# A change to a kernel

A Trainium2 kernel in Tile. Each change is traced through the code before it is run; then its result is given, and at the end why.

## The inputs

From the reference program:

~~~python
kernel_name = 'mk_adj_resnorm_d2_adj_128_db3c4a'
def setup_inputs(seed: int = 0):
    np.random.seed(seed)
    _w = jnp.asarray
    def _rec_inputs():
        import jax
        import jax.numpy as jnp
        _gk = jax.random.key(seed)
        x = -0.003407 + 1.001 * jax.random.normal(jax.random.fold_in(_gk, 1), (2708, 128), jnp.float32)
        _a = jax.random.bernoulli(jax.random.fold_in(_gk, 2), 0.0014771, (2708, 2708))
        _a = jnp.logical_or(_a, jnp.swapaxes(_a, -1, -2))
        _a = jnp.logical_or(_a, jnp.eye(2708, dtype=bool))
        _af = _a.astype(jnp.float32)
        _af = _af * jax.random.uniform(jax.random.fold_in(_gk, 3), (2708, 2708), jnp.float32, 0.05, 5.06092)
        adj = _af
        return x, adj
    x, adj = _rec_inputs()
    def _L0_gnn_setup():
        import jax, jax.numpy as jnp
        import numpy as np
        N = 1024
        D = 128
        H = 8
        key = jax.random.key(seed)
        ks = jax.random.split(key, 7)
        s = (D * H) ** (-0.5)
        return {'x': jax.random.normal(ks[0], (N, D), dtype=jnp.float32), 'spatial_encoding': jax.random.normal(ks[1], (N, N), dtype=jnp.float32), 'edge_encoding': jax.random.normal(ks[2], (N, N), dtype=jnp.float32), 'Wq': jax.random.normal(ks[3], (D * H, D), dtype=jnp.float32) * s, 'Wk': jax.random.normal(ks[4], (D * H, D), dtype=jnp.float32) * s, 'Wv': jax.random.normal(ks[5], (D * H, D), dtype=jnp.float32) * s, 'Wo': jax.random.normal(ks[6], (D, D * H), dtype=jnp.float32) * s}
    _L0_gnn_all = _L0_gnn_setup()
    _L0_gnn_in = {k: v for k, v in _L0_gnn_all.items() if k in ('Wq', 'Wk', 'Wv', 'Wo', )}
    del _L0_gnn_all
    def _L1_gnn_setup():
        import jax, jax.numpy as jnp
        import numpy as np
        N = 16384
        DIM_IN = 128
        DIM_OUT = 128
        HIDDEN = (DIM_IN + DIM_OUT) // 2
        def gcn(x, adj, W, b):
            return adj @ (x @ W) + b
        key = jax.random.key(seed)
        ks = jax.random.split(key, 8)
        s_in = 1.0 / np.sqrt(DIM_IN)
        s_h = 1.0 / np.sqrt(HIDDEN)
        return {'x': jax.random.normal(ks[0], (N, DIM_IN), dtype=jnp.float32), 'adj': jax.random.uniform(ks[1], (N, N), dtype=jnp.float32) * (1.0 / N), 'W2': jax.random.uniform(ks[2], (DIM_IN, HIDDEN), minval=-s_in, maxval=s_in, dtype=jnp.float32), 'b2': jnp.zeros((HIDDEN,), dtype=jnp.float32), 'W4': jax.random.uniform(ks[3], (HIDDEN, DIM_OUT), minval=-s_h, maxval=s_h, dtype=jnp.float32), 'b4': jnp.zeros((DIM_OUT,), dtype=jnp.float32), 'res_w': jax.random.uniform(ks[4], (DIM_OUT, HIDDEN), minval=-s_h, maxval=s_h, dtype=jnp.float32), 'res_b': jax.random.uniform(ks[5], (DIM_OUT,), minval=-s_h, maxval=s_h, dtype=jnp.float32)}
    _L1_gnn_all = _L1_gnn_setup()
    _L1_gnn_in = {k: v for k, v in _L1_gnn_all.items() if k in ('W2', 'b2', 'W4', 'b4', 'res_w', 'res_b', )}
    del _L1_gnn_all
    return {
        "x": x,
        "adj": adj,
        "L0_gnn_Wq": _L0_gnn_in["Wq"],
        "L0_gnn_Wk": _L0_gnn_in["Wk"],
        "L0_gnn_Wv": _L0_gnn_in["Wv"],
        "L0_gnn_Wo": _L0_gnn_in["Wo"],
        "L1_gnn_W2": _L1_gnn_in["W2"],
        "L1_gnn_b2": _L1_gnn_in["b2"],
        "L1_gnn_W4": _L1_gnn_in["W4"],
        "L1_gnn_b4": _L1_gnn_in["b4"],
        "L1_gnn_res_w": _L1_gnn_in["res_w"],
        "L1_gnn_res_b": _L1_gnn_in["res_b"],
    }
~~~

## The kernel

This version passes the check below. Parts that the changes do not touch are left out, as marked.

~~~python
from contextlib import ExitStack
import concourse.bass as bass
import concourse.tile as tile
from concourse import mybir
from concourse.bass import ds, ts
from concourse.masks import make_identity
from concourse._compat import with_exitstack
F32 = mybir.dt.float32
F32R = mybir.dt.float32r
I32 = mybir.dt.int32
AF = mybir.ActivationFunctionType
ALU = mybir.AluOpType
AX = mybir.AxisListType
PSUM = bass.MemoryType.PSUM
DRAM = bass.MemoryType.DRAM
P = 128
H = 8
GB = 4
NB = 512
QB = 452
VW = H + 1
SUM_LOW = 1e-6
SUM_HIGH = 1e30
NEAR_LOW = 1e-30
NEAR_HIGH = 1e18
EPS = 1e-5
def chunks(n, w):
    return [(i, min(w, n - i)) for i in range(0, n, w)]
def interleave(plan, blocks, short, amid=(), bufs=4, patience=0.1):
    SCORES, SAME_ROWS, AFTER_SHORT, SHOWN, PRODUCT, SHORT_PRODUCT, AGAIN, ADD, OVERLAP, COPY, MULTIPLY, HOP = (
        0.40, 0.2, 0.31, 0.15, 0.89, 0.96, 0.80, 1.04, 0.03, 0.56, 3.1, 0.12)
    EXP, EXP_ADDED, EXP_TILE = 0.07, 0.14, 0.37
    PROJECT, TAKE, SPLIT = 0.5, 0.36, 1.0
# ... lines 34 to 36 left out
    for i, (pieces, two, _) in enumerate(plan):
# ... lines 38 to 45 left out
    ready, summed, queue, sums, again = {}, {}, [], None, False
# ... lines 47 to 71 left out
        at, what = soon[0] if soon else min(starts)
# ... lines 73 to 82 left out
        again = False
# ... lines 84 to 110 left out
def ends_of(plan, short):
    last = {}
    for i, (pieces, two, _) in enumerate(plan):
        for m in [m for p in pieces for m, _ in p] + [two]:
            last[m] = i
    order = sorted(last, key=lambda m: (last[m], m != short, m))
    return order[0], order[-1]
@with_exitstack
def graph_attention_gcn(ctx: ExitStack, tc: tile.TileContext, x, xT, adj, adjT, adjP,
                        WqT, WkT, WvT, WoT, W2, b2, W4, b4, res_wT, res_b, out):
    nc = tc.nc
    N, D = x.shape
    R = N * D
    NG = D // GB
    MC = chunks(N, P)
    NM = len(MC)
    NBS = chunks(N, NB)
    QBS = chunks(N, QB)
    NU = NM - 1
    SHORT = MC[NU][1]
    assert SHORT <= 32
    TWO_EXP = (2, 3, 5, 8, 10, 12, 14, 17, 20)
    half_scale = 0.5 * D ** -0.5
    const = ctx.enter_context(tc.tile_pool(name="const", bufs=1))
    dram = ctx.enter_context(tc.tile_pool(name="dram", bufs=1, space=DRAM))
    ident = const.tile([P, P], F32, name="ident")
    make_identity(nc, ident)
    qs = dram.tile([4 * H, R], F32, name="qs")
    ks = dram.tile([2 * H, R], F32, name="ks")
    vs = dram.tile([R, H], F32, name="vs")
    os_ = dram.tile([H + 1, R], F32, name="os")
    near_exp = {(b, m): dram.tile([P, QB], F32, name=f"ne{b}_{m}") for b in range(len(QBS)) for m in TWO_EXP}
    ends = const.tile([P, 2, len(QBS) * len(TWO_EXP)], F32, name="ends")
    wo = const.tile([P, H, D], F32, name="wo")
    w2, w4 = (const.tile([P, P], F32, name=f"w{i}") for i in range(2))
    near0 = const.tile([P, N], F32, name="near0")
    ot0 = const.tile([P, H + 1, P], F32, name="ot0")
    x0 = const.tile([P, D], F32, name="x0")
    b2_sb, b4_sb, rb_sb, bias = (const.tile([P, 1], F32, name=f"b{i}") for i in range(4))
# ... lines 150 to 155 left out
    with ExitStack() as s:
        kept = s.enter_context(tc.tile_pool(name="kept", bufs=1))
        raw = s.enter_context(tc.tile_pool(name="raw", bufs=1))
        kpool = s.enter_context(tc.tile_pool(name="kpool", bufs=2))
        qpool = s.enter_context(tc.tile_pool(name="qpool", bufs=2))
        cols = s.enter_context(tc.tile_pool(name="cols", bufs=9))
        twos = s.enter_context(tc.tile_pool(name="twos", bufs=3))
        ecols = s.enter_context(tc.tile_pool(name="ecols", bufs=7))
        k_short = [kept.tile([P, P], F32R, name=f"k_short{i}") for i in range(2)]
        v_short = [kept.tile([P, P], F32, name=f"v_short{i}") for i in range(2)]
        vals = [kept.tile([P, NU, GB * VW], F32, name=f"vals{i}") for i in range(2)]
        v_first = [kept.tile([P, P], F32, name=f"v_first{i}") for i in range(2)]
# ... lines 168 to 178 left out
        for m in range(NU):
            if m not in TWO_EXP:
                pairs += [[(m, 0), (m, 1)], [(m, 2), (m, 3)]]
            elif left_over.index(m) % 2:
                m0 = left_over[left_over.index(m) - 1]
                pairs.append([(m0, 0 if m0 == NU else left_out[m0]), (m, left_out[m])])
        cuts = (0, 4, 6, 9, 12, 15, 19, 22, 26, len(pairs))
        plan = [(pairs[cuts[i] : cuts[i + 1]], m, [j for j in range(GB) if j != left_out[m]])
                for i, m in enumerate(TWO_EXP)]
        assert sum(len(pieces) for pieces, _, _ in plan) == 2 * (NU - len(TWO_EXP)) + 5
        assert max(len(pieces) for pieces, _, _ in plan) <= 4
        first_chunk, last_chunk = ends_of(plan, NU)
        assert NU not in (first_chunk, last_chunk)
        steps = [(g, b, i) for g in range(NG) for b in range(len(QBS)) for i in range(len(plan))]
        def chunks_of(tiles):
            (m, _), (m1, _) = tiles
            return m if m == m1 else (m, m1)
        loads = []
        for g in range(NG):
            for b in range(len(QBS)):
                for pieces, two, _ in plan:
                    for m in [chunks_of(p) for p in pieces] + [-1 - two]:
                        if (g, b, m) not in loads[-3:]:
                            loads.append((g, b, m))
        groups, raw_keys, values, queries, adj_cols, exp_cols, acc = {}, {}, {}, {}, {}, {}, {}
        def load_keys(g, h, queue=nc.sync):
            if h == 0:
                groups[g] = kpool.tile([P, NU, P], F32R, tag="k", name="k"), k_short[g % 2], vals[g % 2], v_short[g % 2]
                raw_keys[g] = raw.tile([P, N], F32R, tag="k_raw", name="k_raw")
            queue.dma_start(raw_keys[g][ds(2 * H * h, 2 * H), :].bitcast(F32), ks[:, ds((GB * g + h // 2) * N, N)])
        def order_keys(g, i, copy=nc.gpsimd.tensor_copy):
            t, (k, kz, _, _) = raw_keys[g], groups[g]
            if i < 8:
                n = P // 8
                copy(k[:, :, ts(i, n)], t[:, ts(i, n * NU)].rearrange("p (q c) -> p c q", c=NU))
            else:
                for j in range(GB):
                    r = ds(32 * j, 32)
                    copy(kz[r, ds(32 * j, SHORT)], t[r, ds(P * NU, SHORT)])
        def load_values(g, j):
            if j == 0:
                values[g] = raw.tile([P, GB, NU * H], F32, tag="v_raw", name="v_raw")
            vz = v_short[g % 2]
            r0 = (GB * g + j) * N
            nc.sync.dma_start(values[g][:, j, :], vs[ds(r0, P * NU), :].rearrange("(p c) e -> p (c e)", c=NU))
            nc.sync.dma_start(vz[ds(32 * j, SHORT), ds(32 * j, H)], vs[ds(r0 + P * NU, SHORT), :])
        def spread_values(g, j):
            to = vals[g % 2].rearrange("p c (j e) -> p j c e", e=VW)
            v = values[g][:, j, :].rearrange("p (c e) -> p c e", e=H)
            nc.gpsimd.tensor_copy(to[:, j, :, :H], v)
            nc.gpsimd.tensor_copy(v_first[g % 2][:, ds(32 * j, H)], v[:, first_chunk, :])
        def load_q(g, b, j, queue=nc.sync):
            n0, nw = QBS[b]
            if j == 0:
                queries[g, b] = qpool.tile([P, QB], F32R, tag="q", name="q")
            queue.dma_start(queries[g, b][ds(32 * j, 32), :nw].bitcast(F32), qs[:, ds((GB * g + j) * N + n0, nw)])
        chunk_rows = adjP.rearrange("(c p) n -> p c n", p=P)
        def load_adj(n, queue=nc.sync):
            g, b, m = loads[n]
            n0, nw = QBS[b]
            if isinstance(m, tuple):
                t = adj_cols[g, b, m] = twos.tile([P, 2, QB], F32, tag="two", name="two")
                x, x1 = ((i + 1) % NM for i in m)
                queue.dma_start(t[:, :, :nw], chunk_rows[:, ds(x, 2, step=x1 - x), ds(n0, nw)])
            elif m < 0 and g > 0:
                t = exp_cols[g, b, -1 - m] = ecols.tile([P, QB], F32, tag="ecol", name="ecol")
                queue.dma_start(t[:, :nw], near_exp[b, -1 - m][:, :nw])
            else:
                t = adj_cols[g, b, m] = cols.tile([P, QB], F32, tag="col", name="col")
                m = -1 - m if m < 0 else m
                queue.dma_start(t[:, :nw], chunk_rows[:, m + 1, ds(n0, nw)])
        ahead = 8
        epool = s.enter_context(tc.tile_pool(name="weights", bufs=5))
        ppool = s.enter_context(tc.tile_pool(name="products", bufs=4))
        opool = s.enter_context(tc.tile_pool(name="sums", bufs=2))
        proj = s.enter_context(tc.tile_pool(name="proj", bufs=1))
        ps = s.enter_context(tc.tile_pool(name="ps_s", bufs=2, space=PSUM))
        pq = s.enter_context(tc.tile_pool(name="ps_q", bufs=1, space=PSUM))
        pa = s.enter_context(tc.tile_pool(name="ps_a", bufs=1, space=PSUM))
        s.enter_context(tc.manual_schedule())
        projections = (WkT, ks), (WqT, qs), (WvT, vs)
        FIRST = 2
        assert GB * N <= P * P
        quarters = [(c, i, h) for c in range(FIRST, NM) for i in range(3) for h in range(4)]
        QW = 2 * P
        given = {}
        def flat(t, n=1):
            t = t.rearrange("p a b -> p (a b)")
            return t if n == 1 else t.rearrange("p (n w) -> p n w", n=n)
        def load_quarter(n):
            c, i, h = quarters[n]
            i0, mi = MC[c]
            if i == h == 0:
                given[c] = proj.tile([P, P], F32, tag="xc", name="xc")
                nc.sync.dma_start(given[c][:, :mi], xT[:, ds(i0, mi)])
            given[c, i, h] = proj.tile([P, QW], F32, tag="wc", name="wc")
            nc.sync.dma_start(given[c, i, h], projections[i][0][:, ts(h, QW)])
        def project(n):
            c, i, h = quarters[n]
            i0, mi = MC[c]
            dst = projections[i][1]
            pp = ps.tile([P, 2, NB], F32, tag="s", name="s")
            nc.tensor.matmul(pp[:mi, 0, :QW], given[c][:, :mi], given.pop((c, i, h)), start=True, stop=True)
            a = proj.tile([P, QW], F32, tag="pa", name="pa")[:mi]
            nc.vector.tensor_scalar_mul(a, pp[:mi, 0, :QW], half_scale if i == 1 else 1.0)
            def load():
                if n + 1 < len(quarters):
                    load_quarter(n + 1)
            if i == 2:
                to = dst.rearrange("(i g) e -> i (g e)", g=P)[ds(i0, mi), ts(h, QW)]
                return [lambda: nc.sync.dma_start(to, a), load]
            o = proj.tile([P, 2, QW], F32R, tag="pr", name="pr")[:mi]
            def split():
                nc.gpsimd.tensor_copy(o[:, 0], a)
                nc.gpsimd.tensor_sub(o[:, 1], a, o[:, 0].bitcast(F32))
            def store(l, at):
                nc.sync.dma_start(dst.rearrange("r (i g) -> i r g", g=P)[ds(i0, mi), ds(H * at + 2 * h, 2)],
                                  o[:, l].bitcast(F32).rearrange("p (e g) -> p e g", g=P))
            def stores(l):
                for at in (2 * l, 2 * l + 1) if i == 1 else (l,):
                    store(l, at)
            return [split, load, lambda: stores(0), lambda: stores(1)]
        first_w = flat(epool.tile([P, 8, QB], F32, tag="e", name="e"))
        first_x = flat(ppool.tile([P, 3, QB], F32, tag="w", name="w"))
        nc.sync.dma_start(first_x[:, : FIRST * P], xT[:, : FIRST * P])
        for i in range(3):
            nc.scalar.dma_start(first_w[:, ds(2 * NB * i, 2 * NB)], projections[i][0])
        for n in range(3):
            load_adj(n, nc.scalar)
        warm = ps.tile([P, 2, NB], F32, tag="s", name="s")
        for _ in range(8):
            nc.tensor.matmul(warm[:, 0, :P], ident, ident, start=True, stop=True)
        def project_all(c, i, o):
            f = half_scale if i == 1 else 1.0
            for h in range(2):
                pp = ps.tile([P, 2, NB], F32, tag="s", name="s")[:, 0]
                nc.tensor.matmul(pp, first_x[:, ts(c, P)], first_w[:, ts(2 * i + h, NB)], start=True, stop=True)
                r = ts(h, NB)
                if i == 2:
                    nc.scalar.copy(o[:, r], pp)
                    continue
                hi, lo = (o[:, ds(2 * NB * l + NB * h, NB)] for l in range(2))
                nc.scalar.mul(hi.bitcast(F32R), pp, f)
                nc.vector.scalar_tensor_tensor(lo.bitcast(F32R), pp, f, hi, ALU.mult, ALU.subtract)
        def put(o, c, i, rows, part=0, queue=nc.sync):
            r0, n = rows
            dst, r = projections[i][1], ds(c * P + r0, n)
            if i == 2:
                queue.dma_start(dst.rearrange("(i g) e -> i (g e)", g=P)[r], o[ds(r0, n), : 2 * NB])
                return
            l = part // 2 if i == 1 else part
            queue.dma_start(dst.rearrange("r (i g) -> i r g", g=P)[r, ts(part, H)],
                            o[ds(r0, n), ts(l, 2 * NB)].rearrange("p (e g) -> p e g", g=P))
        n_near = -(-((GB * N - 1) // P + 1) // 16) * 16
        assert n_near < P
        near_rows, far_rows, whole = (0, n_near), (n_near, P - n_near), (0, P)
        k0, q0 = (flat(epool.tile([P, 8, QB], F32, tag="e", name="e")) for _ in range(2))
        v0 = flat(ppool.tile([P, 3, QB], F32, tag="w", name="w"))
        project_all(0, 0, k0)
        for l in range(2):
            put(k0, 0, 0, near_rows, l)
        project_all(0, 1, q0)
        for part in range(4):
            put(q0, 0, 1, near_rows, part)
        for h in range(8):
            load_keys(0, h, nc.scalar if h in (1, 3) else nc.sync)
        project_all(0, 2, v0)
        put(v0, 0, 2, whole, queue=nc.scalar)
        for j in range(GB):
            load_q(0, 0, j)
        for n in range(3, 5):
            load_adj(n)
        for j in range(GB):
            load_values(0, j)
        for n in range(5, ahead):
            load_adj(n)
        for l in range(2):
            put(k0, 0, 0, far_rows, l)
        for part in range(4):
            put(q0, 0, 1, far_rows, part)
        load_quarter(0)
        k1, v1 = near0, wo.rearrange("g e f -> g (e f)")
        q1 = flat(epool.tile([P, 8, QB], F32, tag="e", name="e"))
        for i, o in enumerate((k1, q1, v1)):
            project_all(1, i, o)
        jobs = [lambda part=part: put(q1, 1, 1, whole, part) for part in range(4)]
        jobs += [lambda l=l: put(k1, 1, 0, whole, l) for l in range(2)]
        jobs += [lambda: put(v1, 1, 2, whole)]
        def order_first(c, copy):
            copy(groups[0][0][:, ds(c, 3), :], raw_keys[0][:, : P * NU].rearrange("p (q c) -> p c q", c=NU)[:, ds(c, 3), :])
        assert NU == 21
        for c, copy in ((0, nc.vector.tensor_copy), (3, nc.scalar.copy), (6, nc.gpsimd.tensor_copy), (9, nc.vector.tensor_copy),
# ... lines 371 to 375 left out
        def first_exp(b, m):
            nw = QBS[b][1]
            t = ecols.tile([P, QB], F32, tag="ecol", name="ecol")
            x = b * len(TWO_EXP) + TWO_EXP.index(m)
            nc.scalar.activation(t[:, :nw], adj_cols[0, b, -1 - m][:, :nw], AF.Exp, scale=2.0,
                                 accum_out=ends[:, 1, x : x + 1])
            nc.sync.dma_start(near_exp[b, m][:, :nw], t[:, :nw])
            exp_cols[0, b, m] = t
        def look_at_near(g, b, m):
            x = TWO_EXP.index(m)
            if (len(TWO_EXP) - 1 - x) // 2 == g - NG + 5:
                nc.vector.tensor_reduce(ends[:, 0, ds(b * len(TWO_EXP) + x, 1)], exp_cols[g, b, m][:, : QBS[b][1]],
                                        AX.X, ALU.min)
        def score(to, g, b, m, j):
            nw = QBS[b][1]
            k, kz, _, _ = groups[g]
            q = queries[g, b][:, :nw]
            if m == NU:
                nc.tensor.matmul(to[:, :nw], kz, q, start=True, stop=True)
            else:
                r = ds(32 * j, 32)
                nc.tensor.matmul(to[:, :nw], k[r, m, :], q[r], start=True, stop=True)
        def add_near(e, st, g, b, tiles, at):
            nw = QBS[b][1]
            m = chunks_of(tiles)
            a = adj_cols[g, b, m]
            a = a[:, :, :nw] if isinstance(m, tuple) else a[:, :nw].unsqueeze(1).to_broadcast([P, 2, nw])
            nc.vector.tensor_add(e[:, ds(at, 2), :nw], st[:, :, :nw], a)
        def add_up(g, b, m, tiles):
            nw = QBS[b][1]
            _, _, v, vz = groups[g]
            if m == first_chunk:
                acc[g, b] = pa.tile([P, NB], F32, tag="acc", name="acc")
# ... lines 409 to 421 left out
        def hand_on(g, b):
            n0, nw = QBS[b]
            o = opool.tile([P, QB], F32, tag="o", name="o")
            nc.vector.tensor_copy(o[:, :nw], acc.pop((g, b))[:, :nw])
            last = (g, b) == (NG - 1, len(QBS) - 1)
            def store(j):
                (nc.gpsimd if last else nc.sync).dma_start(os_[:, ds((GB * g + j) * N + n0, nw)], o[ds(32 * j, H + 1), :nw])
            stores = [lambda j=j: store(j) for j in range(GB)]
            while last and stores:
                stores.pop(0)()
            return stores
# ... lines 433 to 438 left out
        sums = []
        loaded = ahead
        for what, n, c, beside in interleave(plan, len(steps) // len(plan), NU, amid, bufs=5):
# ... lines 442 to 459 left out
            if c == 0:
# ... lines 461 to 479 left out
                e = epool.tile([P, 8, QB], F32, tag="e", name="e")
                sp = pq.tile([P, 3, NB], F32, tag="p", name="p")
                w = ppool.tile([P, 3, QB], F32, tag="w", name="w")
# ... lines 483 to 485 left out
            st = ps.tile([P, 2, NB], F32, tag="s", name="s")
# ... lines 487 to 495 left out
            if c == len(pieces) - 1:
                look_at_near(g, b, two)
                if n == len(steps) - 1:
                    quotient = opool.tile([P, QB], F32, tag="o", name="o")[:, :P]
# ... lines 500 to 505 left out
    keep = ctx.enter_context(tc.tile_pool(name="keep1", bufs=1))
    stat = ctx.enter_context(tc.tile_pool(name="stat", bufs=4))
    rw = keep.tile([P, P], F32, name="rw")
    eps = keep.tile([P, 1], F32, name="eps")
    n_fine = keep.tile([1, 1], I32, name="n_fine")
    def statistics(mv, y, w):
        st = stat.tile([P, nc.vector.BN_STATS_DIM], F32, tag="st", name="st")
        nc.vector.bn_stats(st[:w], y)
        nc.vector.bn_aggr(mv, st[:w])
    def layernorm(to, y, w):
        mv = stat.tile([P, nc.vector.BN_AGGR_DIM], F32, tag="mv", name="mv")
        statistics(mv[:w], y, w)
        sd = stat.tile([P, 1], F32, tag="sd", name="sd")
        nc.scalar.activation(sd[:w], mv[:w, 1:2], AF.Sqrt, bias=eps[:w])
        rs = stat.tile([P, 1], F32, tag="rs", name="rs")
        nc.vector.reciprocal(rs[:w], sd[:w])
        nc.vector.tensor_scalar(to, y, mv[:w, 0:1], rs[:w], ALU.subtract, ALU.mult)
    def finish(s):
        NR = 6
        one = s.enter_context(tc.tile_pool(name="one", bufs=1))
        two = s.enter_context(tc.tile_pool(name="two", bufs=2))
        sb = s.enter_context(tc.tile_pool(name="end", bufs=3))
        rpool = s.enter_context(tc.tile_pool(name="rows", bufs=NR))
        cols = s.enter_context(tc.tile_pool(name="near", bufs=20))
        turned = s.enter_context(tc.tile_pool(name="turned", bufs=1, space=PSUM))
        mixed = s.enter_context(tc.tile_pool(name="mixed", bufs=1, space=PSUM))
        wide = s.enter_context(tc.tile_pool(name="wide", bufs=1, space=PSUM))
        s.enter_context(tc.manual_schedule())
        x1 = one.tile([P, NM, D], F32, name="x1")
        hw = one.tile([P, NM, D], F32, name="hw")
        lhT = one.tile([P, N], F32, name="lhT")
        reach = one.tile([P, 2, NM], F32, name="reach")
        mvs = one.tile([P, NM, nc.vector.BN_AGGR_DIM], F32, name="mvs")
# ... lines 539 to 541 left out
        four = one.tile([P, 4, 32], F32, name="four")
        nc.gpsimd.memset(four, 0.0)
        given, rows, turns, made, near = {0: (ot0, x0)}, {0: near0}, {}, {}, {}
        accs = [wide.tile([P, NB], F32, tag=f"acc{k}", name="acc1") for k in range(len(NBS))]
        short_rounds = [5, 4, 3, 2], [1, 0]
        row_group = {k: r for ks in short_rounds for r, k in enumerate(ks)}
        WIDE = 3 * 32 + SHORT
        def load(c):
            i0, w = MC[c]
            ot = sb.tile([P, H + 1, P], F32, tag="ot", name="ot")
            nc.sync.dma_start(ot[:w], o3[ds(i0, w)])
            xt = sb.tile([P, D], F32, tag="xt", name="xt", bufs=4)
            if w < P:
                nc.gpsimd.memset(xt, 0.0)
            for r in range(1 if w == P else 4):
                nc.sync.dma_start(xt[ds(32 * r, w)], x[ds(i0, w), :])
            given[c] = ot, xt
        def load_rows(m):
            m0, mw = MC[m]
            rows[m] = rpool.tile([P, N], F32, tag="rows", name="rows")
            if mw == P:
                nc.sync.dma_start(rows[m], adjT[ds(m0, mw), :])
            for k, r in row_group.items() if mw < P else ():
                nc.sync.dma_start(rows[m][ds(32 * r, mw), ds(*NBS[k])], adjT[ds(m0, mw), ds(*NBS[k])])
        def divide(c):
            w, ot = MC[c][1], given[c][0] if c else ot0
            if c:
                rd = two.tile([P, P], F32, tag="rd", name="rd")
                nc.vector.reciprocal(rd[:w], ot[:w, H, :])
                nc.vector.tensor_mul(ot[:w, :H, :], ot[:w, :H, :], rd[:w].unsqueeze(1).to_broadcast([w, H, P]))
            for i, op in enumerate((ALU.min, ALU.max)):
                nc.vector.tensor_reduce(reach[:w, i, c : c + 1], ot[:w, H, :], AX.X, op)
        def turn(c, h):
            w, ot = MC[c][1], given[c][0]
            pt = turned.tile([P, 4, P], F32, tag="pt", name="pt")
            for e in range(4):
                nc.tensor.transpose(pt[:, e, :w], ot[:w, 4 * h + e, :], ident[:w, :w])
            turns[c, h] = two.tile([P, 4, P], F32, tag=f"oT{h}", name="oT")
            if w == P:
                nc.scalar.copy(turns[c, h], pt)
            else:
                nc.gpsimd.memset(turns[c, h], 0.0)
                nc.scalar.copy(turns[c, h].rearrange("p e (r i) -> p e r i", r=4)[:, :, :, :w],
                               pt[:, :, :w].unsqueeze(2).to_broadcast([P, 4, 4, w]))
        def mix(c):
            w = P if c < NM - 1 else WIDE
            made[c] = mixed.tile([P, NB], F32, tag="py", name="py")
            for e in range(H):
                nc.tensor.matmul(made[c][:w, :D], turns[c, e // 4][:, e % 4, :w], wo[:, e, :], start=(e == 0), stop=(e == H - 1))
        def add_x(c):
            w = P if c < NM - 1 else WIDE
            y = two.tile([P, D], F32, tag="y", name="y")
            nc.vector.tensor_add(y[:w], made.pop(c)[:w, :D], given.pop(c)[1][:w])
            statistics(mvs[:w, c, :], y[:w], w)
            sd = stat.tile([P, 1], F32, tag="sd", name="sd")
            nc.scalar.activation(sd[:w], mvs[:w, c, 1:2], AF.Sqrt, bias=eps[:w])
            rs = stat.tile([P, 1], F32, tag="rs", name="rs")
            nc.vector.reciprocal(rs[:w], sd[:w])
            nc.vector.tensor_scalar(x1[:w, c, :], y[:w], mvs[:w, c, 0:1], rs[:w], ALU.subtract, ALU.mult)
        def spread(m, ks):
            for k in ks:
                n0, nw = NBS[k]
                nc.tensor.matmul(accs[k][:, :nw], x1[:, m, :], (rows[m])[:, ds(n0, nw)], start=(m == 0), stop=False)
        def spread_short(ks, to, xs, first=(), last=False):
            for k in ks:
                n0, nw = NBS[k]
                r = ds(32 * row_group[k], SHORT)
                nc.tensor.matmul(to[k][:, :nw], xs[r, NM - 1, :], rows[NM - 1][r, ds(n0, nw)], start=k in first, stop=last)
        NK = len(NBS)
        resident = {0, *range(NM - NR, NM)}
        wanted = [(k, m) for k in range(NK) for m in range(NM) if m not in resident]
        def fetch(n=1):
            for k, m in wanted[:n]:
                (n0, nw), (m0, mw) = NBS[k], MC[m]
                near[k, m] = cols.tile([P, NB], F32, tag="near", name="near")
                nc.sync.dma_start(near[k, m][:mw, :nw], adjT[ds(m0, mw), ds(n0, nw)])
            del wanted[:n]
# ... lines 619 to 652 left out
        def take(k):
            nw = NBS[k][1]
            summed[k] = two.tile([P, NB], F32, tag="summed", name="summed")
            (nc.vector.tensor_copy if k % 2 else nc.scalar.copy)(summed[k][:, :nw], accs[k][:, :nw])
        def hidden(k):
            n0, nw = NBS[k]
            pl = turned.tile([P, NB], F32, tag="pt", name="pl")
            nc.tensor.matmul(pl[:, :nw], w2, summed.pop(k)[:, :nw], start=True, stop=True)
            nc.vector.tensor_scalar(lhT[:, ds(n0, nw)], pl[:, :nw], b2_sb, None, ALU.add)
        def hidden_values(k):
            cs = block_chunks[k]
            ph = mixed.tile([P, 4, P], F32, tag="py", name="ph")
# ... lines 665 to 677 left out
        def begin(k):
            sums2[k] = wide.tile([P, NB], F32, tag=f"acc{NK - 1 - k}", name="acc2")
        def collect(k, ms, first, last):
            n0, nw = NBS[k]
            if first:
                begin(k)
            for i, m in enumerate(ms):
                mw = MC[m][1]
                t = rows[m][:mw, ds(n0, nw)] if m in resident else near.pop((k, m))[:mw, :nw]
                nc.tensor.matmul(sums2[k][:, :nw], hw[:mw, m, :], t, start=(first and i == 0), stop=False)
                fetch()
            if last:
                nc.tensor.matmul(sums2[k][:, :nw], rw, lhT[:, ds(n0, nw)], start=False, stop=True)
        embeds = {}
        def embed(k):
            nw = NBS[k][1]
            embeds[k] = two.tile([P, NB], F32, tag="eT", name="eT")
            nc.vector.tensor_scalar(embeds[k][:, :nw], sums2.pop(k)[:, :nw], bias, None, ALU.add)
        def results(k):
            n0, nw = NBS[k]
            cs, eT = block_chunks[k], embeds.pop(k)
            pe = turned.tile([P, 4, P], F32, tag="pt", name="pe")
# ... lines 700 to 702 left out
            y, o = (two.tile([P, 4, D], F32, tag=t, name=t) for t in ("y4", "o4"))
            mv = stat.tile([P, 4, nc.vector.BN_AGGR_DIM], F32, tag="mv4", name="mv4")
# ... lines 705 to 708 left out
            sds, rss = (stat.tile([P, 4], F32, tag=t, name=t) for t in ("sd4", "rs4"))
# ... lines 710 to 720 left out
        def judge():
            fine = one.tile([P, 5], F32, name="fine")
            finite = one.tile([P, NM * nc.vector.BN_AGGR_DIM], F32, name="finite")
# ... lines 724 to 727 left out
            for i, (a, way, limit, op) in enumerate(bounds):
                end = one.tile([P, 1], F32, name=f"end{i}")
                nc.vector.tensor_reduce(end, a, AX.X, way)
                nc.vector.tensor_scalar(fine[:, 1 + i : 2 + i], end, limit, None, op)
            every, ones = (one.tile([P, 1], F32, name=n) for n in ("every", "ones"))
            nc.vector.tensor_reduce(every, fine, AX.X, ALU.min)
            nc.gpsimd.memset(ones, 1.0)
            def settle():
                pf = mixed.tile([P, NB], F32, tag="py", name="pf")
                nc.tensor.matmul(pf[:1, :1], every, ones, start=True, stop=True)
                nc.vector.tensor_copy(n_fine, pf[:1, :1])
# ... lines 739 to 763 left out
        for ks in short_rounds:
# ... lines 765 to 777 left out
    def again(keep):
        x1, xw, hw, ys = (keep.tile([P, NM, D], F32, name=n) for n in ("x1", "xw", "hw", "ys"))
        lhT = keep.tile([P, N], F32, name="lhT")
        nc.gpsimd.memset(ys[:, NM - 1, :], 0.0)
        mvs = keep.tile([P, NM, nc.vector.BN_AGGR_DIM], F32, name="mvs")
        nc.gpsimd.memset(mvs, 1.0)
        def layer0_out(sb, ps, pa):
            o3 = os_.rearrange("e (i g) -> i e g", g=P)
            given, turned, made = {}, {}, {}
            def load(c):
                i0, w = MC[c]
                ot = sb.tile([P, H + 1, P], F32, tag="ot", name="ot")
                nc.sync.dma_start(ot[:w], o3[ds(i0, w)])
                xt = sb.tile([P, D], F32, tag="xt", name="xt")
                nc.sync.dma_start(xt[:w], x[ds(i0, w), :])
                given[c] = ot, xt
            def divide(c):
                w, ot = MC[c][1], given[c][0]
                rd = sb.tile([P, P], F32, tag="rd", name="rd")
                nc.vector.reciprocal(rd[:w], ot[:w, H, :])
                on = sb.tile([P, H, P], F32, tag="on", name="on")
                nc.vector.tensor_mul(on[:w], ot[:w, :H, :], rd[:w].unsqueeze(1).to_broadcast([w, H, P]))
                pt = ps.tile([P, H, P], F32, tag="wide", name="pt")
                for e in range(H):
                    nc.tensor.transpose(pt[:, e, :w], on[:w, e, :], ident[:w, :w])
                turned[c] = sb.tile([P, H, P], F32, tag="oT", name="oT")
                nc.scalar.copy(turned[c][:, :, :w], pt[:, :, :w])
            def project(c):
                w, oT = MC[c][1], turned.pop(c)
                made[c] = pa.tile([P, NB], F32, tag="py", name="py", bufs=2)
                for e in range(H):
                    nc.tensor.matmul(made[c][:w, :D], oT[:, e, :w], wo[:, e, :], start=(e == 0), stop=(e == H - 1))
            def add_x(c):
                w = MC[c][1]
                nc.vector.tensor_add(ys[:w, c, :], made.pop(c)[:w, :D], given.pop(c)[1][:w])
                statistics(mvs[:w, c, :], ys[:w, c, :], w)
# ... lines 814 to 824 left out
            sd, rs = (sb.tile([P, NM], F32, tag=n, name=n) for n in ("sds", "rss"))
            nc.scalar.activation(sd, mvs[:, :, 1], AF.Sqrt, bias=eps)
            nc.vector.reciprocal(rs, sd)
            for c0 in range(0, NM, 4):
                cs = range(c0, min(c0 + 4, NM))
                px = pa.tile([P, 4, P], F32, tag="px", name="px")
                x1T = sb.tile([P, 4, P], F32, tag="x1T", name="x1T")
                pw = pa.tile([P, 4, P], F32, tag="pw", name="pw")
# ... lines 833 to 846 left out
        def layer1(s, cols):
            sb = s.enter_context(tc.tile_pool(name="sb2", bufs=3))
            ps = s.enter_context(tc.tile_pool(name="ps2", bufs=2, space=PSUM))
            pa = s.enter_context(tc.tile_pool(name="pa2", bufs=2, space=PSUM))
            def propagate(src, n0, nw, last=None):
                acc = ps.tile([P, NB], F32, tag="wide", name="acc1")
                for m, (m0, mw) in enumerate(MC):
                    t = cols.tile([P, NB], F32, tag="col", name="col1")
                    nc.sync.dma_start(t[:mw, :nw], adjT[ds(m0, mw), ds(n0, nw)])
                    nc.tensor.matmul(acc[:, :nw], src[:mw, m, :], t[:mw, :nw], start=(m == 0),
                                     stop=(last is None and m == NM - 1))
                if last is not None:
                    nc.tensor.matmul(acc[:, :nw], *last, start=False, stop=True)
                return acc
            for n0, nw in NBS:
                acc = propagate(xw, n0, nw)
                nc.vector.tensor_scalar(lhT[:, ds(n0, nw)], acc[:, :nw], b2_sb, None, ALU.add)
                for i, w in chunks(nw, P):
                    ph = pa.tile([P, NB], F32, tag="narrow", name="ph")
                    nc.tensor.matmul(ph[:w, :D], lhT[:, ds(n0 + i, w)], w4, start=True, stop=True)
                    nc.scalar.copy(hw[:w, (n0 + i) // P, :], ph[:w, :D])
            for n0, nw in NBS:
                acc = propagate(hw, n0, nw, (rw, lhT[:, ds(n0, nw)]))
                eT = sb.tile([P, NB], F32, tag="eT", name="eT")
                nc.vector.tensor_scalar(eT[:, :nw], acc[:, :nw], bias, None, ALU.add)
                for i, w in chunks(nw, P):
                    pe = pa.tile([P, NB], F32, tag="narrow", name="pe")
                    nc.tensor.transpose(pe[:w, :D], eT[:, ds(i, w)], ident)
                    y = sb.tile([P, D], F32, tag="y", name="y1")
                    nc.vector.tensor_add(y[:w], pe[:w, :D], x1[:w, (n0 + i) // P, :])
                    o = sb.tile([P, D], F32, tag="xo", name="xo")
                    layernorm(o[:w], y[:w], w)
                    nc.sync.dma_start(out[ds(n0 + i, w), :], o[:w])
        def rest():
            with ExitStack() as s:
                cols = s.enter_context(tc.tile_pool(name="cols1", bufs=24))
                with ExitStack() as t:
                    sb = t.enter_context(tc.tile_pool(name="sb1", bufs=3))
                    ps = t.enter_context(tc.tile_pool(name="ps1", bufs=2, space=PSUM))
                    pa = t.enter_context(tc.tile_pool(name="psa", bufs=1, space=PSUM))
                    t.enter_context(tc.manual_schedule())
                    layer0_out(sb, ps, pa)
                layer1(s, cols)
        rest()
    rows_fine = nc.values_load(n_fine, min_val=0, max_val=P)
    with tc.If(rows_fine < P):
        with ExitStack() as t:
            attention_with_maxima(t, tc, qs, ks, vs, os_, adj, adjT, ident)
        with ExitStack() as t:
            again(t.enter_context(tc.tile_pool(name="keep2", bufs=1)))
def attention_with_maxima(ctx, tc, qs, ks, vs, os_, adj, adjT, ident):
    nc = tc.nc
    N = adj.shape[0]
    R = qs.shape[1]
    MC, NBS = chunks(N, P), chunks(N, NB)
    NM = len(MC)
    row = ctx.enter_context(tc.tile_pool(name="m_row", bufs=2))
    col = ctx.enter_context(tc.tile_pool(name="m_col", bufs=2))
    sb = ctx.enter_context(tc.tile_pool(name="m_sb", bufs=1))
    ep = ctx.enter_context(tc.tile_pool(name="m_e", bufs=2))
    ps = ctx.enter_context(tc.tile_pool(name="m_ps", bufs=2, space=PSUM))
    pa = ctx.enter_context(tc.tile_pool(name="m_pa", bufs=1, space=PSUM))
    with tc.For_i(0, R // N // GB) as g:
        k, kl = (sb.tile([P, N], F32, name=n) for n in ("m_k", "m_kl"))
        q, ql = (sb.tile([P, N], F32, name=n) for n in ("m_q", "m_ql"))
# ... lines 912 to 924 left out
        v = sb.tile([P, NM, P], F32, name="m_v")
# ... lines 926 to 929 left out
        for n0, nw in NBS:
            neg = sb.tile([P, NB // P, P], F32, name="m_neg")
            nc.gpsimd.memset(neg, 0.0)
            for c, (i, w) in enumerate(chunks(nw, P)):
                near = row.tile([P, N], F32, name="m_near")
                nc.sync.dma_start(near[:w], adj[ds(n0 + i, w), :])
                part = sb.tile([P, GB, len(NBS)], F32, name="m_part")
                for m, (m0, mw) in enumerate(NBS):
                    for j in range(GB):
                        st = ps.tile([P, NB], F32, name="m_s")
                        nc.tensor.matmul(st[:w, :mw], q[ds(32 * j, H), ds(n0 + i, w)],
                                         k[ds(32 * j, H), ds(m0, mw)], start=True, stop=True)
                        u = ep.tile([P, NB], F32, name="m_u")
# ... lines 943 to 946 left out
            pn = pa.tile([P, NB], F32, name="m_pn")
            for c, (i, w) in enumerate(chunks(nw, P)):
                nc.tensor.transpose(pn[:, ds(i, w)], neg[:w, c, :], ident[:w, :w])
            qn = sb.tile([P, NB], F32, name="m_qn")
            nc.vector.tensor_add(qn[:, :nw], pn[:, :nw], q[:, ds(n0, nw)])
            acc = pa.tile([P, NB], F32, name="m_acc")
            for m, (m0, mw) in enumerate(MC):
                near = col.tile([P, NB], F32, name="m_cols")
                nc.sync.dma_start(near[:mw, :nw], adjT[ds(m0, mw), ds(n0, nw)])
                for j in range(GB):
                    st = ps.tile([P, NB], F32, name="m_s")
                    nc.tensor.matmul(st[:mw, :nw], kl[ds(32 * j, H + 1), ds(m0, mw)],
                                     qn[ds(32 * j, H + 1), :nw], start=True, stop=True)
                    e = ep.tile([P, NB], F32, name="m_w")
# ... lines 961 to 964 left out
            o = sb.tile([P, NB], F32, name="m_o")
# ... lines 966 to 968 left out
def kernel(x, adj, L0_gnn_Wq, L0_gnn_Wk, L0_gnn_Wv, L0_gnn_Wo, L1_gnn_W2, L1_gnn_b2,
# ... lines 970 to 978 left out
    def by_head(w):
        return np.asarray(w).reshape(d, H, d).transpose(2, 1, 0).reshape(d, H * d)
# ... lines 981 to 999 left out
    for name, a in given.items():
        a = np.ascontiguousarray(a)
        arrays[f"in_{name}"] = a
        args[name] = nc.dram_tensor(f"in_{name}", a.shape, mybir.dt.from_np(a.dtype), kind="ExternalInput").ap()
    args["out"] = nc.dram_tensor("out_0", x.shape, F32, kind="ExternalOutput").ap()
# ... lines 1005 to 1009 left out
~~~

## The check

Each version is built for the chip and then run in the instruction-level simulator with its race detector on. The run must end, and the outputs must be finite and agree with the reference within bounds. A version can fail by a data race, a semaphore race, a deadlock, NaN or inf, wrong values, a read of memory that it has not written, or a refusal by the build. The simulator fills memory that was never written with NaN and refuses most reads of bytes that still belong to an earlier tile. Tile gives a tile its slot at its first write; tiles of one tag take their slots in the order in which the code first writes them, while other ready work may be reordered; a deadlock over slots is found when the kernel is built.

## Change 1, to the kernel above

~~~diff
--- before.py
+++ after.py
@@ -202,10 +202,11 @@
                             loads.append((g, b, m))
         groups, raw_keys, values, queries, adj_cols, exp_cols, acc = {}, {}, {}, {}, {}, {}, {}
         def load_keys(g, h, queue=nc.sync):
+            j, copy_of = (0, 2, 0, 2, 1, 3, 1, 3)[h], h // 2 % 2
             if h == 0:
                 groups[g] = kpool.tile([P, NU, P], F32R, tag="k", name="k"), k_short[g % 2], vals[g % 2], v_short[g % 2]
                 raw_keys[g] = raw.tile([P, N], F32R, tag="k_raw", name="k_raw")
-            queue.dma_start(raw_keys[g][ds(2 * H * h, 2 * H), :].bitcast(F32), ks[:, ds((GB * g + h // 2) * N, N)])
+            queue.dma_start(raw_keys[g][ds(32 * j + copy_of, 2 * H, step=2), :].bitcast(F32), ks[:, ds((GB * g + j) * N, N)])
         def order_keys(g, i, copy=nc.gpsimd.tensor_copy):
             t, (k, kz, _, _) = raw_keys[g], groups[g]
             if i < 8:
@@ -227,11 +228,15 @@
             v = values[g][:, j, :].rearrange("p (c e) -> p c e", e=H)
             nc.gpsimd.tensor_copy(to[:, j, :, :H], v)
             nc.gpsimd.tensor_copy(v_first[g % 2][:, ds(32 * j, H)], v[:, first_chunk, :])
-        def load_q(g, b, j, queue=nc.sync):
+        def load_q(g, b, j, half=None, queue=nc.sync):
             n0, nw = QBS[b]
-            if j == 0:
+            if j == 0 and not half:
                 queries[g, b] = qpool.tile([P, QB], F32R, tag="q", name="q")
-            queue.dma_start(queries[g, b][ds(32 * j, 32), :nw].bitcast(F32), qs[:, ds((GB * g + j) * N + n0, nw)])
+            to, at = queries[g, b], ds((GB * g + j) * N + n0, nw)
+            if half is None:
+                queue.dma_start(to[ds(32 * j, 32), :nw].bitcast(F32), qs[:, at])
+            else:
+                queue.dma_start(to[ds(32 * j + 2 * H * half, 2 * H), :nw].bitcast(F32), qs[: 2 * H, at])
         chunk_rows = adjP.rearrange("(c p) n -> p c n", p=P)
         def load_adj(n, queue=nc.sync):
             g, b, m = loads[n]
@@ -291,17 +296,20 @@
             def split():
                 nc.gpsimd.tensor_copy(o[:, 0], a)
                 nc.gpsimd.tensor_sub(o[:, 1], a, o[:, 0].bitcast(F32))
-            def store(l, at):
-                nc.sync.dma_start(dst.rearrange("r (i g) -> i r g", g=P)[ds(i0, mi), ds(H * at + 2 * h, 2)],
+            def store(l, rows):
+                nc.sync.dma_start(dst.rearrange("r (i g) -> i r g", g=P)[ds(i0, mi), rows],
                                   o[:, l].bitcast(F32).rearrange("p (e g) -> p e g", g=P))
             def stores(l):
-                for at in (2 * l, 2 * l + 1) if i == 1 else (l,):
-                    store(l, at)
+                if i == 1:
+                    for again in range(2):
+                        store(l, ds(2 * H * again + 4 * h + l, 2, step=2))
+                else:
+                    store(l, ds(H * l + 2 * h, 2))
             return [split, load, lambda: stores(0), lambda: stores(1)]
         first_w = flat(epool.tile([P, 8, QB], F32, tag="e", name="e"))
         first_x = flat(ppool.tile([P, 3, QB], F32, tag="w", name="w"))
         nc.sync.dma_start(first_x[:, : FIRST * P], xT[:, : FIRST * P])
-        for i in range(3):
+        for i in (1, 0, 2):
             nc.scalar.dma_start(first_w[:, ds(2 * NB * i, 2 * NB)], projections[i][0])
         for n in range(3):
             load_adj(n, nc.scalar)
@@ -311,7 +319,12 @@
         def project_all(c, i, o):
             f = half_scale if i == 1 else 1.0
             for h in range(2):
-                pp = ps.tile([P, 2, NB], F32, tag="s", name="s")[:, 0]
+                if i == 1:
+                    pp = ps.tile([P, 2, NB], F32, tag="s", name="s")[:, 0]
+                elif h:
+                    pp = pa.tile([P, NB], F32, tag="acc", name="acc")
+                else:
+                    pp = pq.tile([P, 3, NB], F32, tag="p", name="p")[:, 0]
                 nc.tensor.matmul(pp, first_x[:, ts(c, P)], first_w[:, ts(2 * i + h, NB)], start=True, stop=True)
                 r = ts(h, NB)
                 if i == 2:
@@ -326,41 +339,54 @@
             if i == 2:
                 queue.dma_start(dst.rearrange("(i g) e -> i (g e)", g=P)[r], o[ds(r0, n), : 2 * NB])
                 return
-            l = part // 2 if i == 1 else part
-            queue.dma_start(dst.rearrange("r (i g) -> i r g", g=P)[r, ts(part, H)],
+            l = part % 2
+            rows = ds(2 * H * (part // 2) + l, H, step=2) if i == 1 else ts(l, H)
+            queue.dma_start(dst.rearrange("r (i g) -> i r g", g=P)[r, rows],
                             o[ds(r0, n), ts(l, 2 * NB)].rearrange("p (e g) -> p e g", g=P))
         n_near = -(-((GB * N - 1) // P + 1) // 16) * 16
         assert n_near < P
         near_rows, far_rows, whole = (0, n_near), (n_near, P - n_near), (0, P)
         k0, q0 = (flat(epool.tile([P, 8, QB], F32, tag="e", name="e")) for _ in range(2))
         v0 = flat(ppool.tile([P, 3, QB], F32, tag="w", name="w"))
+        project_all(0, 1, q0)
+        for l in range(2):
+            put(q0, 0, 1, near_rows, l)
         project_all(0, 0, k0)
         for l in range(2):
             put(k0, 0, 0, near_rows, l)
-        project_all(0, 1, q0)
-        for part in range(4):
-            put(q0, 0, 1, near_rows, part)
+        project_all(0, 2, v0)
+        k1, v1 = near0, wo.rearrange("g e f -> g (e f)")
+        q1 = flat(epool.tile([P, 8, QB], F32, tag="e", name="e"))
+        project_all(1, 1, q1)
+        for j in range(3):
+            for half in range(2):
+                load_q(0, 0, j, half)
         for h in range(8):
-            load_keys(0, h, nc.scalar if h in (1, 3) else nc.sync)
-        project_all(0, 2, v0)
-        put(v0, 0, 2, whole, queue=nc.scalar)
-        for j in range(GB):
-            load_q(0, 0, j)
+            load_keys(0, h, nc.scalar if h % 2 else nc.sync)
+        for half in range(2):
+            load_q(0, 0, 3, half)
+        project_all(1, 0, k1)
+        project_all(1, 2, v1)
         for n in range(3, 5):
+            load_adj(n)
+        put(v0, 0, 2, whole)
+        for n in range(5, ahead):
             load_adj(n)
         for j in range(GB):
             load_values(0, j)
-        for n in range(5, ahead):
-            load_adj(n)
         for l in range(2):
             put(k0, 0, 0, far_rows, l)
-        for part in range(4):
-            put(q0, 0, 1, far_rows, part)
+        for l in range(2):
+            put(q0, 0, 1, far_rows, l)
+        for l in range(2):
+            put(q0, 0, 1, whole, 2 + l)
         load_quarter(0)
-        k1, v1 = near0, wo.rearrange("g e f -> g (e f)")
-        q1 = flat(epool.tile([P, 8, QB], F32, tag="e", name="e"))
-        for i, o in enumerate((k1, q1, v1)):
-            project_all(1, i, o)
+        warm = ps.tile([P, 2, NB], F32, tag="s", name="s")
+        for _ in range(6):
+            nc.tensor.matmul(warm[:, 0, :P], ident, ident, start=True, stop=True)
+        for j in (0, 2, 1, 3):
+            r = ds(32 * j, 32)
+            nc.tensor.matmul(warm[:, 0, :QB], raw_keys[0][r, :P], raw_keys[0][r, :QB], start=True, stop=True)
         jobs = [lambda part=part: put(q1, 1, 1, whole, part) for part in range(4)]
         jobs += [lambda l=l: put(k1, 1, 0, whole, l) for l in range(2)]
         jobs += [lambda: put(v1, 1, 2, whole)]
~~~

### Trace

1. The hunks in order.
- `load_keys`: destination becomes `ds(32*j + copy_of, 16, step=2)` of `raw_keys`, with a new head order.
- `load_q`: gains `half`, which loads `qs[:16]` into 16 partitions of tag `q`.
- `store`/`stores`: query rows of `qs` become interleaved hi/lo.
- The `first_w` loads are reordered to (1, 0, 2).
- `project_all`: keys and values use PSUM tags `p` (`pq`) and `acc` (`pa`), queries keep `s`.
- `put`: new row map for `qs`.
- Prologue: projections, puts and loads reordered, and a second `warm` tile with 6 full matmuls and 4 matmuls of 32 rows.

2. Key layout. For h = 0..7, `j` is 0,2,0,2,1,3,1,3 and `copy_of` is 0,0,1,1,0,0,1,1. The pairs are (0,0),(2,0),(0,1),(2,1),(1,0),(3,0),(1,1),(3,1), each once. h=0 writes partitions 0,2,..,30. h=2 writes 1,3,..,31. h=7 writes 97,..,127, the last in range. Partition `32j + 2r + copy` holds `ks` row r, where rows 0-7 are hi and 8-15 are lo. So p=0..15 of a group hold k_hi[p//2] and p=16..31 hold k_lo[(p-16)//2]. All 128 partitions are written. The step lies in dim 0 of a DMA destination. The Trainium skill ("DMA: Bandwidth & Descriptors") says the DGE takes the partition from dim 0 and warns against later dims stepping partitions, and this pattern keeps its partition step in dim 0.

3. Query layout. In `put` with i=1, part 0 gives rows 0,2,..,14 (hi), part 1 rows 1,..,15 (lo), part 2 rows 16,..,30 (hi), part 3 rows 17,..,31 (lo). Row `16a + 2e + l` holds q_l[e]. In `stores`, `ds(16*again + 4*h + l, 2, step=2)` covers e = 2h, 2h+1: h=0, l=0, again=0 gives rows 0,2, and h=3, l=1, again=1 gives 29,31. Both writers agree. Contraction over a group: p=2e is k_hi·q_hi, p=2e+1 is k_hi·q_lo, p=16+2e is k_lo·q_hi, p=17+2e is k_lo·q_lo. All four products appear, so `score` computes the same sum as before. For i=0, `l = part % 2` equals `part` for parts 0 and 1, leaving `ks` as it was.

4. Early reads of `qs`. `n_near`: (4·2708−1)//128+1 = 85, rounded up to 96, so near rows cover columns 0..12287. The largest column read for g=0, b=0 is 3·2708+451 = 8575. `load_q(0,0,j,half)` reads only `qs[:16]`, written by the two `put(q0, 0, 1, near_rows, l)` before it. Rows 16-31 equal rows 0-15 by step 3, so loading the first half twice gives the right tile. The tile is made once, at j=0, half=0 (`not half`), and j=3 fills partitions 96-127. Rows 16-31 for chunk 0 are written by `put(q0, 0, 1, whole, 2 + l)` before the main loop, where later `load_q` calls read all 32 rows. Key reads end at column 4·2708−1 = 10831, inside the near rows. `put(v0, 0, 2, whole)` still precedes `load_values(0, j)`. No early read meets unwritten bytes.

5. PSUM tags. `ps` is 2×2 banks, `pq` 3, `pa` 1, total 8, with no new tag or shape. Tag `p` (one slot) is used in turn by k0, v0, k1, v1 at h=0, and `acc` at h=1. Each tile is read by `nc.scalar.mul` and `scalar_tensor_tensor`, or by `nc.scalar.copy`, directly after its matmul, so each release depends only on earlier instructions. Each output is 512 fp32 columns, one bank. Tag `s` runs warm, q0 h0, q0 h1, q1 h0, q1 h1, then the second `warm`. No slot waits on later work.

6. SBUF slots. Tag `e` holds `first_w`, `k0`, `q0`, `q1`, four of five slots, and `q0` is now first written before `k0`. Tag `w` holds `first_x` and `v0`, two of four. `adj` loads 0..7 are the same eight. `k1` and `v1` alias `near0` and `wo` and are written by the same `project_all` calls, still before their `jobs` puts. Slot pressure is unchanged.

7. `attention_with_maxima` also reads `qs`, whose row order changed. Its loading lines 912 to 924 are left out, and it runs only under `tc.If(rows_fine < P)`. The printed lines do not decide this path.

8. The new warm-up loop.
`r = ds(32 * j, 32)`
`nc.tensor.matmul(warm[:, 0, :QB], raw_keys[0][r, :P], raw_keys[0][r, :QB], start=True, stop=True)`
Operands first. Both are F32R in SBUF with the same start partition, K=32, M=128, N=452 ≤ 512. All partitions of `raw_keys[0]` were written by the eight loads in step 2. The operands are legal and initialised.

9. Do these matmuls collide? j=0 reads partitions 0-31 (row tile 0), j=2 reads 64-95 (row tile 64), j=1 row tile 32, j=3 row tile 96. All four write `warm[:, 0, :452]`, bytes 0..1807 of the same bank on all four quadrants. The Trainium skill ("TensorE: Matmul & The Clock Gate") states that matmuls on distinct row groups run concurrently, starting a few ns apart, even though they start and end in program order. The Trainium skill ("PSUM — Partial Sum Buffer") states that different row tiles may not access one bank at the same time, that software must synchronise them, and that such writes raise a collision error. Tile gives two TensorE instructions queue order only, which does not cover different row tiles writing one bank.

10. Does any line separate them? Nothing on another engine reads `warm` between trips, and no manual dependency is added. Each matmul waits only on the DMAs that fill its rows, issued as j=0,2,0,2,1,3,1,3. j=2's data can land before or with j=0's, and a DMA wait in any case does not wait on the preceding matmul's completion. The pair j=0 then j=2 is therefore unordered, and likewise 2→1 and 1→3. By contrast the printed `score` targets give separate banks per tile (`st` has two, `sp` three). The six `ident` matmuls ahead use the full array with one tile position and are safe among themselves. That `warm` is never read does not help, since the conflict is between the writes.

11. Weighing. Layouts, early reads, slots and space close in steps 2 to 6. The fallback path is undecided and conditional on data. The four row-tile matmuls into one bank of `warm` lack a completion order on every schedule, and they sit in the prologue, ahead of the main loop and any output. The forecast is a PSUM bank conflict reported by the race detector, with a refusal at build for the same lines or for the stepped-partition DMA as the lesser alternative.

Verdict before the run: it fails with a data race (chance of passing: 14 in 100).

### Result

The version failed with a data race.

~~~text
PsumBankConflict: PSUM bank conflict (core 0): PE WRITE(s_324) and the earlier PE WRITE(s_324) both use PSUM bank 2, partitions 0-31, and nothing orders them: the earlier instruction is PE instruction #27 and engine PE is only synchronized with PE instructions through #18. PSUM collision: two Tensor Engine matmuls from different row tiles (stationary operands at SBUF partitions 0 and 64, tiling mode 32x128) write the same PSUM bank quadrant (partitions 0-127 and 0-127) without ordering. The PE array runs different row tiles of one tiling mode concurrently; on trn2 this is NRT error 1004 (PSUM_COLLISION) at 4 or more fp32 columns per matmul and silently wrong sums at 1-2 columns.
Prior Instruction I-331 :  PE Matmult wait:S[DMAHW2_49]>=48 out=[dt.float32@s_324_set:[[1024, 128], [1, 452]]] in=[dt.float32r@k_raw_269_set:[[2708, 32], [1, 452]], dt.float32r@k_raw_269_set:[[2708, 32], [1, 128]]] start_tensor_calc=True stop_tensor_calc=True tile_size=(32, 128) tile_position=(0, 0)  update:S[PE_49]++1
Current Instruction I-332 :  PE Matmult wait:S[DMAHW3_49]>=48 out=[dt.float32@s_324_set:[[1024, 128], [1, 452]]] in=[dt.float32r@k_raw_269_set+173312:[[2708, 32], [1, 452]], dt.float32r@k_raw_269_set+173312:[[2708, 32], [1, 128]]] start_tensor_calc=True stop_tensor_calc=True tile_size=(32, 128) tile_position=(64, 0)  update:S[PE_49]++1
~~~

## Trying a fix

Steps 9 and 10 found this fault. I-331 (`j=0`, stationary operand at partition 0) and I-332 (`j=2`, partition 64) both write PSUM bank 2 of `s_324`, the second `warm`, and each waits only on a DMA. A repair must remove the differing row tiles; separate banks alone would leave unread writes ahead of later tag `s` matmuls.

~~~diff
--- before.py
+++ after.py
@@ -385,7 +385,6 @@
         for _ in range(6):
             nc.tensor.matmul(warm[:, 0, :P], ident, ident, start=True, stop=True)
-        for j in (0, 2, 1, 3):
-            r = ds(32 * j, 32)
-            nc.tensor.matmul(warm[:, 0, :QB], raw_keys[0][r, :P], raw_keys[0][r, :QB], start=True, stop=True)
+        for _ in range(4):
+            nc.tensor.matmul(warm[:, 0, :QB], raw_keys[0][:, :P], raw_keys[0][:, :QB], start=True, stop=True)
         jobs = [lambda part=part: put(q1, 1, 1, whole, part) for part in range(4)]
         jobs += [lambda l=l: put(k1, 1, 0, whole, l) for l in range(2)]
~~~

All ten matmuls into the second `warm` now use 128 rows at one tile position, so queue order suffices; no slot or byte is added. The first key matmul now waits for all eight key loads, all issued earlier. The later 32-row scores follow a full-array write, a pairing that I-331 after the `ident` matmuls passed. The remaining risks are a hidden fault in the reordered prologue and left-out lines that may depend on the old `qs` row order. Chance of passing: 82 in 100.

The patched version passed the check.

The pass confirms that one tile position cures the fault, with later tag `s` matmuls in the same bank; it was not run on a chip. The patch gives up starting on each 32-row group as its keys land. "A repair must remove the differing row tiles" is too strong: a completion wait between the four matmuls would also do. The remark on later tag `s` matmuls leans on left-out `score` calls and was not tested.

## Why change 1 failed

The deciding rule is in the message and in the PSUM skill page cited in step 9, which agree: different row tiles of one tiling mode run concurrently and may not write one bank at once, and queue order does not separate them. Before the change the prologue's warm-up used only `ident`, over the full array.

A chip would be harmed too (not run). When two of these writes overlap, 452 columns is above the 4 at which the run ends with error 1004, although no output depends on `warm`.

The trace in hindsight. Steps 9 and 10 decided it and named the pair j=0 then j=2, which the message reports. The pairs 2→1 and 1→3 likely conflict too, but the run stopped first.

The patched version keeps the `step=2` DMA in `load_keys`, the interleaved `qs` rows and the `p` and `acc` tags. The build accepts them and the simulator passes them; on a chip they are not run.

The remark in step 10 that `score` gets separate banks rested on left-out calls. Step 7 stays open, since the failing run stopped in the prologue and the passing run does not show whether `attention_with_maxima` executed.

To carry over. When a change adds matmuls whose operands start at different 32-row partition groups, compare the banks and quadrants of their PSUM outputs: where different row tiles of one tiling mode write one quadrant of one bank, queue order is not enough. They need a completion wait or an explicit drain between them, separate banks or quadrants, or one row tile as in the patch, even when they are warm-up work whose result nobody reads.
